# A change to a kernel

A Trainium2 kernel in Tile for eight cores. Each change is traced through the code before it is run; then its result is given, and at the end why.

## The inputs

From the reference program:

~~~python
kernel_name = 'mk_vit_tower_d1_tok_img768_r4_a41bc5'
~~~

The reference program's inputs, by name, type and shape, before any split over the cores:

~~~text
x: bfloat16 [16, 3, 96, 96]
L0_tok_conv_w: bfloat16 [192, 3, 16, 16]
L0_tok_conv_b: bfloat16 [192]
L0_tok_pos_table: bfloat16 [1024, 192]
L0_attn_w_in: bfloat16 [576, 192]
L0_attn_w_out: bfloat16 [192, 192]
L0_ffn_Wg: bfloat16 [128, 192]
L0_ffn_e_bias: bfloat16 [128]
L0_ffn_W_gate_up: bfloat16 [128, 192, 928]
L0_ffn_W_down: bfloat16 [128, 464, 192]
L0_ffn_Wsg: bfloat16 [192, 928]
L0_ffn_Wsu: bfloat16 [192, 928]
L0_ffn_Wsd: bfloat16 [928, 192]
~~~

## The kernel

This version passes the check below. Parts that the changes do not touch are left out, as marked.

~~~python
import contextlib
import numpy as np
import ml_dtypes
import concourse.bass as bass
from concourse import mybir
F32 = mybir.dt.float32
BF = mybir.dt.bfloat16
HF = mybir.dt.float16
I16 = mybir.dt.int16
I32 = mybir.dt.int32
ALU = mybir.AluOpType
ACT = mybir.ActivationFunctionType
AX = mybir.AxisListType
ALL8 = ("core_a", "core_b", "hbm")
NT = 6
CH = 96
T = 72
TP = 80
def input_shard_spec():
    return {"x": (ALL8, None, None, None)}
def _consts():
    bf = ml_dtypes.bfloat16
# ... lines 23 to 42 left out
def kernel(tc, ins, outs):
# ... lines 44 to 48 left out
    V, S, P, G, Q = nc.vector, nc.scalar, nc.tensor, nc.gpsimd, nc.sync
    with contextlib.ExitStack() as es:
        sb = es.enter_context(tc.sbuf_pool(name="sb", bufs=1))
        ev1 = sb.tile([1, 8, 4], F32, name="ev1")
        ev2 = sb.tile([1, 8], F32, name="ev2")
        ev3 = sb.tile([1, 8, 8], F32, name="ev3")
        ev4 = sb.tile([1, 8], F32, name="ev4")
        ev5 = sb.tile([1, 8], F32, name="ev5")
        ev6 = sb.tile([96, 8, 12], F32, name="ev6")
        ev7 = sb.tile([96, 8, 4], F32, name="ev7")
        x2all = sb.tile([128, 5, 192], BF, name="x2all")
        wpall = sb.tile([128, 8, 82], BF, name="wpall")
        wwall = sb.tile([128, 8, 80], BF, name="wwall")
        rcv = sb.tile([TP, 8, 192], BF, name="rcv")
        fin = sb.tile([36, 8, 2, 192], BF, name="fin")
        x = ins["x"]
        ptab = ins["L0_tok_pos_table"]
        wgu_d, wd_d = ins["L0_ffn_W_gate_up"], ins["L0_ffn_W_down"]
        xs = sb.tile([96, 12, 96], BF, name="xs")
        def load_x(eng, b, c, sft):
            eng.dma_start(out=xs[32 * c + sft:32 * c + 32:2, 6 * b:6 * b + 6, 0:96 - 8 * sft],
                          in_=x[b, c].rearrange("(f k) w -> k f w", k=16)[:, :, 8 * sft:96])
        posA = sb.tile([82, 192], BF, name="posA")
        posB = sb.tile([81, 192], BF, name="posB")
        def load_pos(eng, k):
            src = ptab[k * 512:k * 512 + 480, :].rearrange("(l r) c -> l r c", r=160)[:, 0:27, :]
            eng.dma_start(out=(posB if k else posA)[0:81, :], in_=src)
        man = tc.manual_schedule(engines={mybir.EngineType.PE, mybir.EngineType.Activation, mybir.EngineType.DVE, mybir.EngineType.Pool})
        man.__enter__()
        dum = sb.tile([1, 4], F32, name="dum")
        V.memset(dum[:], 0.0)
        wz = sb.tile([128, 512], BF, name="wz")
        V.memset(wz[:], 0.0)
        cw = sb.tile([96, 2, 768], BF, name="cw")
        ca = sb.tile([128, 128], BF, name="ca")
        cb = sb.tile([128, 632], BF, name="cb")
        win = sb.tile([96, 6, 192], BF, name="win")
        wout = sb.tile([96, 2, 192], BF, name="wout")
        Q.dma_start(out=cw[:], in_=ins["L0_tok_conv_w"].rearrange("(t p) c k q -> p t (c k q)", p=96))
        S.dma_start(out=ca[:], in_=ca_d[:, :])
        load_x(G, 0, 0, 0)
        load_x(S, 0, 1, 0)
        S.activation(out=dum[0:1, 2:3], in_=dum[0:1, 3:4], func=ACT.Sqrt)
        Q.dma_start(out=win[:], in_=ins["L0_attn_w_in"].rearrange("(p t) c -> p t c", t=6))
        load_x(G, 0, 0, 1)
        load_x(Q, 0, 1, 1)
        load_x(G, 0, 2, 0)
        load_x(Q, 1, 1, 0)
        load_x(G, 0, 2, 1)
        load_x(Q, 1, 1, 1)
        load_x(G, 1, 0, 0)
        load_x(Q, 1, 2, 0)
        load_x(G, 1, 0, 1)
        load_x(G, 1, 2, 1)
        Q.dma_start(out=cb[:], in_=cb_d[:, :])
        load_pos(G, 0)
        load_pos(Q, 1)
        Q.dma_start(out=posA[81:82, :], in_=ins["L0_tok_conv_b"].rearrange("(o c) -> o c", o=1))
        Q.dma_start(out=wout[:], in_=ins["L0_attn_w_out"].rearrange("(p t) c -> p t c", t=2))
        wg = sb.tile([128, 192], BF, name="wg")
        Q.dma_start(out=wg[:], in_=ins["L0_ffn_Wg"][:, :])
        ebias = sb.tile([T, 128], BF, name="ebias")
        Q.dma_start(out=ebias[:], in_=ins["L0_ffn_e_bias"].rearrange("(o c) -> o c", o=1).broadcast_to([T, 128]))
        jcol = sb.tile([128, NT], F32, name="jcol")
        pid = Q.partition_id()
        Q.dma_start(out=jcol[:], in_=jt_d[bass.ds(pid, 1)].rearrange("o p j -> (o p) j"))
        wsg = sb.tile([96, 2, 928], BF, name="wsg")
        Q.dma_start(out=wsg[:], in_=ins["L0_ffn_Wsg"].rearrange("(k p) f -> p k f", k=2))
        wsu = sb.tile([96, 2, 928], BF, name="wsu")
        Q.dma_start(out=wsu[:], in_=ins["L0_ffn_Wsu"].rearrange("(k p) f -> p k f", k=2))
        wsd = sb.tile([116, 4, 384], BF, name="wsd")
        Q.dma_start(out=wsd[:], in_=ins["L0_ffn_Wsd"].rearrange("(a p b) f -> p a (b f)", a=4, b=2))
        cc = es.enter_context(tc.collective(
            replica_groups=[list(range(8))],
            shared_outs=[ev1[:], ev2[:], ev3[:], ev4[:], ev5[:], ev6[:], ev7[:], x2all[:], wpall[:], wwall[:], rcv[:], fin[:]], sems=12))
        sems = list(cc.sems)
        def xchg(k, out, in_, **kw):
            inc = cc.remote_dma_broadcast_einops(out, in_, remote_sem=sems[k], **kw)
            return lambda: cc.wait_inc(sems[k], inc, acquire=[out])
        idb = ca[:]
        tri = cb[:, 0:128]
        oneb = cb[:, 128:256]
        rind = cb[0:8, 256:384]
        slot = cb[:, 384:480]
        iotae = cb[:, 480:481]
        oha = cb[0:82, 488:560]
        ohb = cb[0:81, 560:632]
        onef = sb.tile([1, 128], F32, name="onef")
        V.memset(onef[:], 1.0 / 127.0)
        o127 = sb.tile([1, 128], F32, name="o127")
        V.memset(o127[:], 127.0)
        n1024 = sb.tile([1, T], BF, name="n1024")
        V.memset(n1024[:], -1024.0)
        id1104 = sb.tile([T, T], BF, name="id1104")
        thr2 = sb.tile([128, 2], F32, name="thr2")
        V.memset(thr2[:, 0:1], 0.5)
        V.memset(thr2[:, 1:2], 96.5)
        eps5 = sb.tile([128, 1], F32, name="eps5")
        V.memset(eps5[:], 1e-5)
        vpad = sb.tile([96, 2, 2, 128], BF, name="vpad")
        V.memset(vpad[:], 0.0)
        apad = sb.tile([108, 4, 2, 64], BF, name="apad")
        V.memset(apad[:], 0.0)
        VM = sb.tile([128, 4, 384], BF, name="VM")
        V.memset(VM[:], 0.0)
        st1 = sb.tile([128, 4], F32, name="st1")
        V.memset(st1[:], 1e-8)
        st3 = sb.tile([128, 8], F32, name="st3")
        V.memset(st3[:], 3.0e38)
        x2b = sb.tile([TP, 192], BF, name="x2b")
        V.memset(x2b[:], 0.0)
        wp_ = sb.tile([128, 82], BF, name="wp_")
        V.memset(wp_[:], -1024.0)
        ww_ = sb.tile([128, 80], BF, name="ww_")
        V.memset(ww_[:], 0.0)
        oneT = sb.tile([128, T], F32, name="oneT")
        V.memset(oneT[:], 1.0)
        chs = sb.tile([T, 130], F32, name="chs")
        V.memset(chs[:], 3.0e38)
        idft = sb.tile([128, 128], F32, name="idft")
        G.tensor_copy(out=idft[:], in_=ca[:])
        idf = idft[:]
        hmt = sb.tile([96, 6], F32, name="hmt")
        G.tensor_copy(out=hmt[:], in_=cb[0:96, 481:487])
        with tc.psum_pool(name="psA", bufs=1) as ps:
            def ptile(shape, dt=F32, tag="tp", bufs=3):
                return ps.tile(shape, dt, tag=tag, bufs=bufs, name=tag)
            wps = ptile([128, 512], F32, "ht", 1)
            def heat(n, cols=256):
                for _ in range(n):
                    P.matmul(wps[:, 0:cols], lhsT=wz[:, 0:128], rhs=wz[:, 0:cols], start=True, stop=True)
            heat(7, 512)
            def colred(st, n, op, name):
                tp = ptile([n, 128], F32, "st", 2)
                P.transpose(tp[:], st, idf)
                r = sb.tile([n, 1], F32, name=name)
                V.tensor_reduce(out=r[:], in_=tp[:], op=op, axis=AX.X)
                return r
            def bcred(row, mul, f, op, name, n=8):
                o = ptile([128, n * f], F32, "st", 2)
                P.matmul(o[:], lhsT=mul[:], rhs=row, start=True, stop=True)
                g = sb.tile([128, f], F32, name=name)
                V.tensor_reduce(out=g[:], in_=o[:].rearrange("p (r f) -> p f r", r=n), op=op, axis=AX.X)
                return g
            def recip(a, n, name):
                r = sb.tile([128, n], F32, name=name)
                V.reciprocal(out=r[:], in_=a)
                return r
            cwp = sb.tile([96, 8, 2, 96], BF, name="cwp")
# ... lines 198 to 200 left out
            sw = sb.tile([128, 2], F32, name="sw")
            isw = sb.tile([128, 2], F32, name="isw")
            def wmax(i):
                tpw = ptile([1, 96], F32, "st", 2)
                P.transpose(tpw[:], wmx[:, i:i + 1], idf[0:96, 0:96])
                wm = sb.tile([1, 1], F32, name=f"wm{i}")
                V.tensor_reduce(out=wm[:], in_=tpw[:], op=ALU.max, axis=AX.X)
                return wm
            def wscale(i, wm):
                wb = ptile([128, 1], F32, "st", 2)
                P.matmul(wb[:], lhsT=onef[:], rhs=wm[:], start=True, stop=True)
                V.tensor_scalar(out=sw[:, i:i + 1], in0=wb[:], scalar1=1e-8 / 127.0, scalar2=None, op0=ALU.max)
                V.reciprocal(out=isw[:, i:i + 1], in_=sw[:, i:i + 1])
            wmx = sb.tile([96, 2], F32, name="wmx")
            V.tensor_reduce(out=wmx[:, 0:1], in_=win[:].rearrange("p a b -> p (a b)"), op=ALU.max, axis=AX.X, apply_absolute_value=True)
            cT = sb.tile([96, 8, 192], BF, name="cT")
            for g4 in range(2):
                tp = ptile([96, 4, 192], BF)
                for kk in range(4):
                    for t in range(2):
                        P.transpose(tp[:, kk, t * 96:t * 96 + 96], cwp[:, g4 * 4 + kk, t], idb[0:96, 0:96])
                (V.tensor_copy if g4 % 2 else S.copy)(out=cT[:, g4 * 4:g4 * 4 + 4, :], in_=tp[:])
            wraw = []
            for c in range(2):
                tp = ptile([96, 6, 96], BF)
                for t in range(6):
                    P.transpose(tp[:, t, :], win[:, t, c * 96:c * 96 + 96], idb[0:96, 0:96])
                wr = sb.tile([96, 576], BF, name=f"wraw{c}")
                S.copy(out=wr[:].rearrange("k (p t) -> k t p", t=6), in_=tp[:])
                wraw.append(wr)
                if c == 0:
                    wm0 = wmax(0)
            heat(2)
            wscale(0, wm0)
            heat(5)
            xsf = xs[:].rearrange("p r w -> p (r w)")
            hps = ptile([T, 192], F32, "mm", 2)
            for k in range(8):
                P.matmul(hps[:], lhsT=xsf[:, k::16], rhs=cT[:, k, :], start=(k == 0), stop=False)
            P.matmul(hps[:], lhsT=ohb, rhs=posB[:], start=False, stop=False)
            P.matmul(hps[:], lhsT=oha, rhs=posA[:], start=False, stop=True)
            wq = [sb.tile([96, 576], I16, name=f"wq{c}") for c in range(2)]
            wT = [sb.tile([96, 576], HF, name=f"wT{c}") for c in range(2)]
            V.tensor_scalar(out=wq[0][:], in0=wraw[0][:], scalar1=isw[0:96, 0:1], scalar2=None, op0=ALU.mult)
            S.activation(out=wq[1][:], in_=wraw[1][:], func=ACT.Copy, scale=isw[0:96, 0:1])
            V.tensor_copy(out=wT[0][:], in_=wq[0][:])
            V.tensor_scalar(out=st1[96:128, 0:3], in0=isw[96:128, 0:1].to_broadcast([32, 3]), scalar1=1e-8, scalar2=None, op0=ALU.mult)
            h0 = sb.tile([T, 192], F32, name="h0")
            st_ln = sb.tile([T, 6], F32, name="st_ln")
            mv_ln = sb.tile([T, 2], F32, name="mv_ln")
            V.bn_stats(out=st_ln[:], in_=hps[:])
            V.bn_aggr(out=mv_ln[:], in_=st_ln[:])
            sd_ln = sb.tile([T, 1], F32, name="sd_ln")
            S.activation(out=sd_ln[:], in_=mv_ln[:, 1:2], func=ACT.Sqrt, bias=eps5[0:T, :])
            xT = sb.tile([96, 2, T], F32, name="xT")
            xh = sb.tile([96, 2, T], HF, name="xh")
            xo = sb.tile([96, 2, T], HF, name="xo")
            heat(10)
            V.tensor_copy(out=wT[1][:], in_=wq[1][:])
            rs_ln = sb.tile([T, 1], F32, name="rs_ln")
            V.reciprocal(out=rs_ln[:], in_=sd_ln[:])
            xl = sb.tile([T, 192], F32, name="xl")
            V.tensor_scalar(out=xl[:], in0=hps[:], scalar1=mv_ln[:, 0:1], scalar2=rs_ln[:], op0=ALU.subtract, op1=ALU.mult)
            tpx = ptile([96, 2, T], F32)
            for c in range(2):
                P.transpose(tpx[:, c, :], xl[:, c * 96:c * 96 + 96], idf[0:T, 0:T])
            heat(2)
            V.tensor_copy(out=xh[:], in_=tpx[:])
            V.tensor_tensor(out=xo[:], in0=tpx[:], in1=xh[:], op=ALU.subtract)
            V.tensor_reduce(out=st1[0:96, 3:4], in_=tpx[:].rearrange("p a b -> p (a b)"), op=ALU.max, axis=AX.X, apply_absolute_value=True)
            S.copy(out=h0[:], in_=hps[:])
            S.copy(out=xT[:], in_=tpx[:])
            woq = sb.tile([96, 2, 2, 96], I16, name="woq")
            woT = sb.tile([96, 2, 192], BF, name="woT")
            qkq = ptile([96, 2, T], F32)
            qkk = ptile([96, 2, T], F32, "mm", 2)
            qkv = ptile([96, 2, T], F32, "mm", 2)
            for i, dst in enumerate((qkq, qkk, qkv)):
                for n, (c, xx) in enumerate(((0, xh), (1, xh), (0, xo), (1, xo))):
                    for t in range(2):
                        p0 = 96 * (2 * i + t)
                        P.matmul(dst[:, t, :], lhsT=wT[c][:, p0:p0 + 96], rhs=xx[:, c, :],
                                 start=(n == 0 and t == 0), stop=(n == 3), skip_group_check=True)
            tpo = ptile([96, 2, 2, 96], BF)
            for c in range(2):
                for t in range(2):
                    P.transpose(tpo[:, c, t, :], wout[:, t, c * 96:c * 96 + 96], idb[0:96, 0:96])
            S.activation(out=dum[0:1, 2:3], in_=sd_ln[0:1, 0:1], func=ACT.Exp, scale=0.0)
            wgT = sb.tile([96, 2, 128], F32, name="wgT")
            for i, dst in enumerate((qkq, qkk, qkv)):
                V.tensor_reduce(out=st1[0:96, i:i + 1], in_=dst[:].rearrange("p t n -> p (t n)"), op=ALU.max, axis=AX.X, apply_absolute_value=True)
            m1 = colred(st1[:], 4, ALU.max, "m1")
            e1 = ev1[:].rearrange("o r p -> o (r p)")
            w = xchg(0, e1, m1[:], repeat="R p f -> S f (R p)")
            V.tensor_reduce(out=wmx[:, 1:2], in_=wout[:].rearrange("p a b -> p (a b)"), op=ALU.max, axis=AX.X, apply_absolute_value=True)
            w4 = sb.tile([128, 1], F32, name="w4")
            V.tensor_scalar(out=w4[:], in0=sw[:, 0:1], scalar1=sw[:, 0:1], scalar2=0.25, op0=ALU.mult, op1=ALU.mult)
            r4 = recip(w4[:], 1, "r4")
            V.tensor_scalar(out=r4[:], in0=r4[:], scalar1=1e-8, scalar2=None, op0=ALU.mult)
            heat(9)
            w()
            g1 = bcred(e1, onef, 4, ALU.max, "g1")
            f1 = recip(g1[:], 4, "f1")
            tqs = [sb.tile([96, 2, T], I16, name=f"tq{i}") for i in range(3)]
            qm = sb.tile([96, 2, 2, 6, 36], BF, name="qm")
            tq0 = tqs[0][:].rearrange("p c (i n) -> p c i n", i=2)
            ki = sb.tile([96, 2, T], BF, name="ki")
            S.activation(out=tqs[1][:], in_=qkk[:], func=ACT.Copy, scale=f1[0:96, 1:2])
            V.tensor_scalar(out=tqs[0][:], in0=qkq[:], scalar1=f1[0:96, 0:1], scalar2=None, op0=ALU.mult)
            for h in range(3):
                V.tensor_scalar(out=qm[:, :, :, h, :], in0=tq0, scalar1=hmt[:, h:h + 1], scalar2=None, op0=ALU.mult)
            V.tensor_copy(out=ki[:], in_=tqs[1][:])
            S.activation(out=qm[:, :, :, 5, :], in_=tq0, func=ACT.Copy, scale=hmt[:, 5:6])
            for h in (3, 4):
                V.tensor_scalar(out=qm[:, :, :, h, :], in0=tq0, scalar1=hmt[:, h:h + 1], scalar2=None, op0=ALU.mult)
            S.activation(out=tqs[2][:], in_=qkv[:], func=ACT.Copy, scale=f1[0:96, 2:3])
            st2 = sb.tile([128, 1], F32, name="st2")
            V.tensor_scalar(out=st2[:], in0=f1[:, 0:1], scalar1=f1[:, 1:2], scalar2=r4[:], op0=ALU.mult, op1=ALU.mult)
            heat(12)
            sp = ptile([108, 8, 36], F32, "mm", 2)
            for t3 in range(2):
                for c in range(2):
                    for i in range(2):
                        P.matmul(sp[:, (c * 2 + i) * 2 + t3, :], lhsT=qm[:, c, i, 3 * t3:3 * t3 + 3, :].rearrange("p h n -> p (h n)"),
                                 rhs=ki[:, c, 36 * i:36 * i + 36], start=True, stop=True)
            V.tensor_reduce(out=st2[0:108, :], in_=sp[:].rearrange("p a b -> p (a b)"), op=ALU.max, axis=AX.X, apply_absolute_value=True)
            heat(3)
            m2 = colred(st2[:], 1, ALU.max, "m2")
            w = xchg(1, ev2[:], m2[:], repeat="R p f -> S p (R f)")
            for d in range(2):
                V.tensor_copy(out=vpad[:, :, :, 64 * d:64 * d + 36], in_=tqs[2][:].rearrange("p c (i n) -> p c i n", i=2))
            rowm = sb.tile([108, 8], F32, name="rowm")
            V.tensor_reduce(out=rowm[:], in_=sp[:], op=ALU.max, axis=AX.X)
            sqk = sb.tile([128, 1], F32, name="sqk")
# ... lines 335 to 349 left out
            ss = sb.tile([128, 1], F32, name="ss")
            S1 = sb.tile([108, 8, 36], I16, name="S1")
            Ex = sb.tile([108, 8, 36], F32, name="Ex")
            rmx = sb.tile([108, 8], I16, name="rmx")
            H = [slice(0, 4), slice(4, 8)]
# ... lines 355 to 357 left out
            V.tensor_tensor(out=S1[:, H[0]], in0=S1[:, H[0]], in1=rmx[:, H[0]].unsqueeze(2).to_broadcast([108, 4, 36]), op=ALU.subtract)
            S.activation(out=Ex[:, H[0]], in_=S1[:, H[0]], func=ACT.Exp, scale=ss[0:108, :])
            V.tensor_scalar(out=S1[:, H[1]], in0=sp[:, H[1]], scalar1=f2[0:108, :], scalar2=None, op0=ALU.mult)
            V.tensor_tensor(out=S1[:, H[1]], in0=S1[:, H[1]], in1=rmx[:, H[1]].unsqueeze(2).to_broadcast([108, 4, 36]), op=ALU.subtract)
            S.activation(out=Ex[:, H[1]], in_=S1[:, H[1]], func=ACT.Exp, scale=ss[0:108, :])
            heat(16)
            for hf in H:
                V.tensor_reduce(out=st3[0:108, hf], in_=Ex[:, hf], op=ALU.add, axis=AX.X)
            m3 = colred(st3[:], 8, ALU.min, "m3")
            heat(5)
            e3 = ev3[:].rearrange("o r p -> o (r p)")
            w = xchg(2, e3, m3[:], repeat="R p f -> S f (R p)")
            rs = sb.tile([108, 8], F32, name="rs")
            V.reciprocal(out=rs[:], in_=st3[0:108, :])
            V.tensor_tensor(out=Ex[:], in0=Ex[:], in1=rs[:].unsqueeze(2).to_broadcast([108, 8, 36]), op=ALU.mult)
            wscale(1, wm1)
            s1v = sb.tile([128, 1], F32, name="s1v")
# ... lines 375 to 377 left out
            heat(4)
            w()
            f3 = bcred(e3, o127, 1, ALU.min, "f3", 64)
            tp = ptile([128, 4, 108], BF)
            aT = sb.tile([128, 4, 108], BF, name="aT")
            st4 = sb.tile([128, 1], F32, name="st4")
            heat(5)
            for q2 in range(2):
                V.tensor_scalar(out=apad[:, 2 * q2:2 * q2 + 2, :, 0:36], in0=Ex[:, 4 * q2:4 * q2 + 4].rearrange("p (b t) k -> p b t k", t=2),
                                scalar1=f3[0:108, :], scalar2=128.0, op0=ALU.mult, op1=ALU.add)
                for b in (2 * q2, 2 * q2 + 1):
                    P.transpose(tp[:, b, :], apad[:, b].rearrange("p t k -> p (t k)"), idb[0:108, 0:108])
            V.tensor_scalar(out=st4[:], in0=f3[:], scalar1=rv8[:], scalar2=None, op0=ALU.mult)
            V.tensor_scalar(out=aT[:], in0=tp[:], scalar1=-128.0, scalar2=None, op0=ALU.add)
            heat(4)
            cp = ptile([96, 2, T], F32, "mm", 2)
            for c in range(2):
                for i in range(2):
                    for h in range(3):
                        P.matmul(cp[:, c, 36 * i:36 * i + 36], lhsT=VM[:, c * 2 + i, h * 96:h * 96 + 96],
                                 rhs=aT[:, c * 2 + i, h * 36:h * 36 + 36], start=(h == 0), stop=(h == 2))
            V.tensor_reduce(out=st4[0:96, :], in_=cp[:].rearrange("p a b -> p (a b)"), op=ALU.max, axis=AX.X, apply_absolute_value=True)
            heat(4)
            m4 = colred(st4[:], 1, ALU.max, "m4")
            w = xchg(3, ev4[:], m4[:], repeat="R p f -> S p (R f)")
            V.tensor_scalar(out=woq[:], in0=tpo[:], scalar1=isw[0:96, 1:2], scalar2=None, op0=ALU.mult)
            V.tensor_copy(out=woT[:].rearrange("k c (p t) -> k c t p", t=2), in_=woq[:])
            sa = recip(f3[:], 1, "sa")
            sav = sb.tile([128, 1], F32, name="sav")
            V.tensor_scalar(out=sav[:], in0=sa[:], scalar1=s1v[:], scalar2=sw[:, 1:2], op0=ALU.mult, op1=ALU.mult)
            rav = recip(sav[:], 1, "rav")
            V.tensor_scalar(out=rav[:], in0=rav[:], scalar1=1e-8, scalar2=None, op0=ALU.mult)
            heat(10)
            w()
            g4 = bcred(ev4[:], onef, 1, ALU.max, "g4")
            f4 = recip(g4[:], 1, "f4")
            ct = sb.tile([96, 2, T], I16, name="ct")
            V.tensor_scalar(out=ct[:], in0=cp[:], scalar1=f4[0:96, :], scalar2=None, op0=ALU.mult)
            ci = sb.tile([96, 2, T], BF, name="ci")
            V.tensor_copy(out=ci[:], in_=ct[:])
            st5 = sb.tile([128, 1], F32, name="st5")
            V.tensor_scalar(out=st5[:], in0=f4[:], scalar1=rav[:], scalar2=None, op0=ALU.mult)
            S.activation(out=dum[0:1, 0:1], in_=f4[0:1, :], func=ACT.Sqrt)
            heat(9)
            yp = ptile([96, 2, T], F32, "mm", 2)
            for t in range(2):
                for c in range(2):
                    P.matmul(yp[:, t, :], lhsT=woT[:, c, t * 96:t * 96 + 96], rhs=ci[:, c, :], start=(c == 0), stop=(c == 1))
            V.tensor_reduce(out=st5[0:96, :], in_=yp[:].rearrange("p a b -> p (a b)"), op=ALU.max, axis=AX.X, apply_absolute_value=True)
            heat(4)
            m5 = colred(st5[:], 1, ALU.max, "m5")
            w = xchg(4, ev5[:], m5[:], repeat="R p f -> S p (R f)")
            sco = sb.tile([128, 1], F32, name="sco")
            V.tensor_scalar(out=sco[:], in0=g4[:], scalar1=sav[:], scalar2=None, op0=ALU.mult)
            xq = sb.tile([96, 2, T], F32, name="xq")
            xqh = sb.tile([96, 2, T], I16, name="xqh")
            V.tensor_scalar(out=xqh[:], in0=xT[:], scalar1=f1[0:96, 3:4], scalar2=None, op0=ALU.mult)
            V.tensor_scalar(out=xq[:], in0=xqh[:], scalar1=g1[0:96, 3:4], scalar2=None, op0=ALU.mult)
            wgm = sb.tile([128, 6], F32, name="wgm")
            V.bn_stats(out=wgm[:], in_=wg[:])
            wgv = sb.tile([128, 2], F32, name="wgv")
            V.bn_aggr(out=wgv[:], in_=wgm[:])
            wgc = sb.tile([128, 192], F32, name="wgc")
            V.tensor_scalar(out=wgc[:], in0=wg[:], scalar1=wgv[:, 0:1], scalar2=None, op0=ALU.subtract)
            heat(10)
            w()
            g5 = bcred(ev5[:], onef, 1, ALU.max, "g5")
            f5 = recip(g5[:], 1, "f5")
            sy = sb.tile([128, 1], F32, name="sy")
            r = sb.tile([96, 2, T], F32, name="r")
            yq = sb.tile([96, 2, T], I16, name="yq")
            V.tensor_scalar(out=yq[:], in0=yp[:], scalar1=f5[0:96, :], scalar2=None, op0=ALU.mult)
            V.tensor_scalar(out=sy[:], in0=g5[:], scalar1=sco[:], scalar2=None, op0=ALU.mult)
            V.tensor_scalar(out=r[:], in0=yq[:], scalar1=sy[0:96, :], scalar2=None, op0=ALU.mult)
            V.tensor_tensor(out=r[:], in0=r[:], in1=xq[:], op=ALU.add)
            tpg = ptile([96, 2, 128], F32)
            for k in range(2):
                P.transpose(tpg[:, k, :], wgc[:, 96 * k:96 * k + 96], idf)
            S.copy(out=wgT[:], in_=tpg[:])
            st6 = sb.tile([96, 12], F32, name="st6")
            for c in range(2):
                V.bn_stats(out=st6[:, 6 * c:6 * c + 6], in_=r[:, c, :])
            w = xchg(5, ev6[:], st6[:], repeat="R p f -> S p R f")
            st7 = sb.tile([96, 4], F32, name="st7")
            V.tensor_reduce(out=st7[:, 0:2], in_=r[:], op=ALU.max, axis=AX.X)
            V.tensor_reduce(out=st7[:, 2:4], in_=r[:], op=ALU.min, axis=AX.X)
            w7 = xchg(11, ev7[:], st7[:], repeat="R p f -> S p R f")
            w()
            mv = sb.tile([96, 2, 2], F32, name="mv")
            for c in range(2):
                V.bn_aggr(out=mv[:, c, :], in_=ev6[:, :, 6 * c:6 * c + 6])
            rs6 = sb.tile([96, 2], F32, name="rs6")
            sd6 = sb.tile([96, 2], F32, name="sd6")
            S.activation(out=sd6[:], in_=mv[:, :, 1], func=ACT.Sqrt, bias=eps5[0:96, :])
            w7()
            gx = sb.tile([96, 2], F32, name="gx")
            V.tensor_reduce(out=gx[:], in_=ev7[:, :, 0:2].rearrange("p r f -> p f r"), op=ALU.max, axis=AX.X)
            gn = sb.tile([96, 2], F32, name="gn")
            V.tensor_reduce(out=gn[:], in_=ev7[:, :, 2:4].rearrange("p r f -> p f r"), op=ALU.min, axis=AX.X)
            V.tensor_tensor(out=gx[:], in0=gx[:], in1=mv[:, :, 0], op=ALU.subtract)
            V.tensor_tensor(out=gn[:], in0=mv[:, :, 0], in1=gn[:], op=ALU.subtract)
            V.tensor_tensor(out=gx[:], in0=gx[:], in1=gn[:], op=ALU.max)
            V.reciprocal(out=rs6[:], in_=sd6[:])
            gs = sb.tile([96, 2], F32, name="gs")
            V.tensor_tensor(out=gs[:], in0=gx[:], in1=rs6[:], op=ALU.mult)
            heat(24)
            tp7 = ptile([1, 2, 96], F32, "st", 2)
            for c in range(2):
                P.transpose(tp7[:, c, :], gs[:, c:c + 1], idf[0:96, 0:96])
            rn = sb.tile([96, 2, T], F32, name="rn")
            V.tensor_scalar(out=rn[:, 0], in0=r[:, 0], scalar1=mv[:, 0, 0:1], scalar2=rs6[:, 0:1], op0=ALU.subtract, op1=ALU.mult)
            m7 = sb.tile([1, 1], F32, name="m7")
            V.tensor_reduce(out=m7[:], in_=tp7[:].rearrange("o c p -> o (c p)"), op=ALU.max, axis=AX.X)
            heat(3)
            b7 = ptile([128, 1], F32, "st", 2)
            P.matmul(b7[:], lhsT=onef[:], rhs=m7[:], start=True, stop=True)
            V.tensor_scalar(out=rn[:, 1], in0=r[:, 1], scalar1=mv[:, 1, 0:1], scalar2=rs6[:, 1:2], op0=ALU.subtract, op1=ALU.mult)
            heat(8)
            s7 = sb.tile([128, 1], F32, name="s7")
            V.tensor_scalar(out=s7[:], in0=b7[:], scalar1=1e-8 / 127.0, scalar2=None, op0=ALU.max)
            f7 = recip(s7[:], 1, "f7")
            rnh = sb.tile([96, 2, T], I16, name="rnh")
            V.tensor_scalar(out=rnh[:], in0=rn[:], scalar1=f7[0:96, :], scalar2=None, op0=ALU.mult)
            rq = sb.tile([96, 2, T], BF, name="rq")
            V.tensor_copy(out=rq[:], in_=rnh[:])
            hp = ptile([T, 192], F32, "mm", 2)
            for c in range(2):
                P.matmul(hp[:, 96 * c:96 * c + 96], lhsT=rq[:, c, :], rhs=idb[0:96, 0:96], start=True, stop=True)
            h1 = sb.tile([T, 192], F32, name="h1")
            V.scalar_tensor_tensor(out=h1[:], in0=hp[:], scalar=s7[0:T, :], in1=h0[:], op0=ALU.mult, op1=ALU.add)
            heat(3)
            tph = ptile([96, 2, T], F32)
            for k in range(2):
                P.transpose(tph[:, k, :], h1[:, 96 * k:96 * k + 96], idf[0:T, 0:T])
            st_l2 = sb.tile([T, 6], F32, name="st_l2")
            V.bn_stats(out=st_l2[:], in_=h1[:])
            mv_l2 = sb.tile([T, 2], F32, name="mv_l2")
            V.bn_aggr(out=mv_l2[:], in_=st_l2[:])
            sd_l2 = sb.tile([T, 1], F32, name="sd_l2")
            S.activation(out=sd_l2[:], in_=mv_l2[:, 1:2], func=ACT.Sqrt, bias=eps5[0:T, :])
            S.activation(out=dum[0:1, 0:1], in_=sd_l2[0:1, :], func=ACT.Sigmoid)
            h1T = sb.tile([96, 2, T], F32, name="h1T")
            V.tensor_copy(out=h1T[:], in_=tph[:])
            rs_l2 = sb.tile([T, 1], F32, name="rs_l2")
            V.reciprocal(out=rs_l2[:], in_=sd_l2[:])
            heat(5)
            lp = ptile([T, 128], F32, "mm", 2)
            for k in range(2):
                P.matmul(lp[:], lhsT=h1T[:, k, :], rhs=wgT[:, k, :], start=(k == 0), stop=(k == 1))
            V.tensor_scalar(out=x2b[0:T, :], in0=h1[:], scalar1=mv_l2[:, 0:1], scalar2=rs_l2[:], op0=ALU.subtract, op1=ALU.mult)
            heat(3)
            wx2 = xchg(6, x2all[:], x2b[:], repeat="R (t q) c -> S (R q) t c", sizes={"q": 16})
            tp = ptile([96, 2, T], BF)
            for k in range(2):
                P.transpose(tp[:, k, :], x2b[0:T, 96 * k:96 * k + 96], idb[0:T, 0:T])
            sig = sb.tile([T, 128], F32, name="sig")
            S.activation(out=sig[:], in_=lp[:], func=ACT.Sigmoid, scale=rs_l2[:])
            x2Tb = sb.tile([96, 2, T], BF, name="x2Tb")
            S.copy(out=x2Tb[:], in_=tp[:])
            big = ptile([128, T], F32, "st", 2)
            P.matmul(big[:], lhsT=oneb[0:1, :], rhs=n1024[:], start=True, stop=False)
            heat(7)
            sint = sb.tile([116, 8, T], BF, name="sint")
            sgp, sup = [None, None], [None, None]
            def sh_gu(hf):
                gp = ptile([116, 4, CH], F32)
                up = ptile([116, 4, CH], F32)
                for w_, dst in ((wsg, gp), (wsu, up)):
                    for m in range(4):
                        st = (2 * hf + m // 2) * 232 + m % 2
                        for k in range(2):
                            P.matmul(dst[:, m, 0:T], lhsT=w_[:, k, st:st + 231:2], rhs=x2Tb[:, k, :], start=(k == 0), stop=(k == 1))
                sgp[hf], sup[hf] = gp, up
            def sh_act(hf):
                sg = sb.tile([116, 4, T], BF, name=f"ssg{hf}")
                S.activation(out=sg[:], in_=sgp[hf][:, :, 0:T], func=ACT.Silu)
                return sg
            G.tensor_scalar(out=id1104[:], in0=idb[0:T, 0:T], scalar1=1104.0, scalar2=None, op0=ALU.mult)
            S.activation(out=dum[0:1, 1:2], in_=sig[0:1, 0:1], func=ACT.Silu)
            V.tensor_tensor(out=chs[:, 0:128], in0=sig[:], in1=ebias[:], op=ALU.add)
            mx8 = sb.tile([T, 8], F32, name="mx8")
            V.max(out=mx8[:], in_=chs[:])
            rep = sb.tile([T, 130], F32, name="rep")
            V.match_replace(out=rep[:], in_to_replace=mx8[:], in_values=chs[:], imm_value=-3.0e38)
            msk = sb.tile([T, 128], BF, name="msk")
            V.tensor_tensor(out=msk[:], in0=rep[:, 0:128], in1=chs[:, 0:128], op=ALU.not_equal)
            sh_gu(0)
# ... lines 565 to 567 left out
            cs = sb.tile([128, T], F32, name="cs")
            V.tensor_tensor_scan(out=cs[:], data0=oneT[:], data1=tpm[:], initial=0.0, op0=ALU.mult, op1=ALU.add)
            V.tensor_tensor(out=wp_[:, 0:T], in0=cs[:], in1=big[:], op=ALU.min)
            G.tensor_copy(out=wp_[:, 80:81], in_=cs[:, T - 1:T])
            wpo = xchg(7, wpall[:], wp_[:], repeat="R p f -> S p R f")
            sg0 = sh_act(0)
            wsel = sb.tile([T, 128], F32, name="wsel")
            wsum = sb.tile([T, 1], F32, name="wsum")
            V.scalar_tensor_tensor(out=wsel[:], in0=sig[:], scalar=1.0, in1=msk[:], op0=ALU.mult, op1=ALU.mult, accum_out=wsum[:])
            V.tensor_scalar(out=wsum[:], in0=wsum[:], scalar1=1e-20, scalar2=None, op0=ALU.add)
            V.reciprocal(out=wsum[:], in_=wsum[:])
            wselb = sb.tile([T, 128], BF, name="wselb")
            V.tensor_scalar(out=wselb[:], in0=wsel[:], scalar1=wsum[:], scalar2=2.5, op0=ALU.mult, op1=ALU.mult)
# ... lines 581 to 590 left out
            hsh = sb.tile([T, 192], F32, name="hsh")
            wpo()
            cnt = wpall[:, :, 80]
            tot = sb.tile([128, 1], F32, name="tot")
            V.tensor_reduce(out=tot[:], in_=cnt, op=ALU.add, axis=AX.X)
            ab = sb.tile([128, 2], BF, name="ab")
            V.tensor_tensor(out=ab[:], in0=tot[:].to_broadcast([128, 2]), in1=thr2[:], op=ALU.is_gt)
# ... lines 598 to 603 left out
            inc = sb.tile([128, 8], F32, name="inc")
            V.tensor_tensor_scan(out=inc[:], data0=oneT[:, 0:8], data1=cnt, initial=0.0, op0=ALU.mult, op1=ALU.add)
            idx = sb.tile([128, 2], F32, name="idx")
            V.tensor_tensor(out=idx[:], in0=ip[:], in1=ab[:], op=ALU.mult)
            ysh = ptile([T, 192], F32, "mm", 2)
            def ysh_mm(ms):
                for m in ms:
                    P.matmul(ysh[:], lhsT=sint[:, m, :], rhs=wsd[:, m // 2, 192 * (m % 2):192 * (m % 2) + 192], start=(m == 0), stop=(m == 7))
            ysh_mm(range(3))
            sel = sb.tile([128, 2, NT], BF, name="sel")
# ... lines 614 to 616 left out
            off = sb.tile([128, 8], BF, name="off")
            V.tensor_tensor(out=off[:], in0=inc[:], in1=cnt, op=ALU.subtract)
            s2 = sb.tile([128, 2, NT], BF, name="s2")
            V.tensor_tensor(out=s2[:, 0, :], in0=sel[:, 0, :], in1=sel[:, 1, :], op=ALU.add)
            V.tensor_scalar(out=s2[:, 1, :], in0=sel[:, 1, :], scalar1=-96.0, scalar2=None, op0=ALU.mult)
            ei = sb.tile([1, NT], I32, name="ei")
            V.tensor_copy(out=ei[:], in_=ntp[:, 2:2 + NT])
            nti = sb.tile([1, 2], F32, name="nti")
            V.tensor_copy(out=nti[:], in_=ntp[:, 0:2])
            nt_i = sb.tile([1, 1], I32, name="nt_i")
            V.tensor_tensor(out=nt_i[:], in0=nti[:, 0:1], in1=nti[:, 1:2], op=ALU.add)
            wgu, wdn = [], []
            def load_w(e, a, b, halves=1):
                n = 928 // halves
                for f0 in range(0, 928, n):
                    Q.dma_start(out=a[:, :, f0:f0 + n], in_=wgu_d[bass.ds(e, 1)].rearrange("o (k p) f -> p (o k) f", k=2)[:, :, f0:f0 + n])
                Q.dma_start(out=b[:], in_=wd_d[bass.ds(e, 1)].rearrange("o (a p b) f -> p (o a) (b f)", a=2, b=2))
            for j in range(NT):
                a = sb.tile([96, 2, 928], BF, name=f"wgu{j}")
                b = sb.tile([116, 2, 384], BF, name=f"wdn{j}")
# ... lines 637 to 641 left out
            wmr0 = sb.tile([128, 5, 8, 16], BF, name="wmr0")
# ... lines 643 to 645 left out
            wmr1 = sb.tile([128, 5, 8, 16], BF, name="wmr1")
# ... lines 647 to 650 left out
            offs = sb.tile([8, NT], BF, name="offs")
            V.tensor_copy(out=offs[:], in_=op_[:])
            pcp = ptile([128, 5, NT], F32, "st", 2)
            pc = sb.tile([128, 5, NT], F32, name="pc")
            pw = sb.tile([128, 5, NT], F32, name="pw")
# ... lines 656 to 666 left out
            def tl(nm, shape, dt, j):
                k = (nm, min(j, NT - 1))
                if k not in tiles:
                    tiles[k] = sb.tile(shape, dt, name=f"{nm}{k[1]}")
                return tiles[k]
            pcx = sb.tile([128, 5, 1], F32, name="pcx")
            pwx = sb.tile([128, 5, 1], F32, name="pwx")
            def cols(j):
                return (pc, pw, j) if j < NT else (pcx, pwx, 0)
            def mk_O(j):
                O = tl("O", [128, 5, CH], BF, j)
                pc_, _, c = cols(j)
                if j == 0:
                    for t in range(5):
                        V.tensor_scalar(out=O[:, t, :], in0=slot, scalar1=pc[:, t, j:j + 1], scalar2=None, op0=ALU.is_equal)
                else:
                    V.tensor_tensor(out=O[:], in0=slot.unsqueeze(1).to_broadcast([128, 5, CH]),
                                    in1=pc_[:, :, c:c + 1].to_broadcast([128, 5, CH]), op=ALU.is_equal)
                st_[j] = {"O": O}
            def mk_D(j):
                D = tl("D", [128, 5, 128], BF, j)
                _, pw_, c = cols(j)
                V.tensor_tensor(out=D[:], in0=idb.unsqueeze(1).to_broadcast([128, 5, 128]),
                                in1=pw_[:, :, c:c + 1].to_broadcast([128, 5, 128]), op=ALU.mult)
                st_[j]["D"] = D
# ... lines 692 to 694 left out
            def gather_mm(j, xg):
                O = st_[j]["O"]
                for t in range(5):
                    for k in range(2):
                        P.matmul(xg[:, 96 * k:96 * k + 96], lhsT=x2all[:, t, 96 * k:96 * k + 96], rhs=O[:, t, :], start=(t == 0 and k == 0), stop=(t == 4),
                                 skip_group_check=True)
                xgs = tl("xgs", [96, 2, CH], BF, j)
                V.tensor_copy(out=xgs[:].rearrange("p a b -> p (a b)"), in_=xg[:])
                st_[j].update(xgs=xgs)
            heat(1)
            V.tensor_tensor(out=hsh[:], in0=ysh[:], in1=h1[:], op=ALU.add)
            V.tensor_copy(out=pw[:], in_=pcw[:])
            gather_mm(0, g0p)
            heat(7)
        with tc.psum_pool(name="psB", bufs=1) as ps:
            def ptile(shape, dt, tag, bufs=1):
                return ps.tile(shape, dt, tag=tag, bufs=bufs, name=tag)
            acc = [ptile([128, 512], F32, f"acc{i}") for i in range(2)]
            def gather(j):
                gather_mm(j, ptile([96, 192], F32, "xg"))
            def transp(j):
                O, D = st_[j]["O"], st_[j]["D"]
                OT = tl("OT", [CH, 5, 128], BF, j)
                ota = ptile([CH, 512], F32, "ot")
                for t in range(4):
                    P.matmul(ota[:, 128 * t:128 * t + 128], lhsT=O[:, t, :], rhs=D[:, t, :], start=(t == 0), stop=True, skip_group_check=True)
                otb = st_[j]["ub"][0:CH, 384:512]
                P.matmul(otb, lhsT=O[:, 4, :], rhs=D[:, 4, :], start=True, stop=True, skip_group_check=True)
                S.copy(out=OT[:, 0:4, :].rearrange("p a b -> p (a b)"), in_=ota[:])
                S.copy(out=OT[:, 4, :], in_=otb)
                st_[j]["OT"] = OT
            def gateup(j):
# ... lines 727 to 736 left out
                sg = tl("sg", [116, 4, CH], BF, j)
                S.activation(out=sg[:], in_=gp[:], func=ACT.Silu)
                it = tl("it", [116, 4, CH], BF, j)
                V.tensor_tensor(out=it[:], in0=up, in1=sg[:], op=ALU.mult)
                st_[j]["it"] = it
            def down(j):
                it = st_[j]["it"]
                yp = ptile([CH, 200], F32, "y", 2)
                for m in range(4):
                    P.matmul(yp[:, 0:192], lhsT=it[:, m, :], rhs=wdn[j][:, m // 2, 192 * (m % 2):192 * (m % 2) + 192], start=(m == 0), stop=(m == 3))
                ys = tl("ys", [CH, 192], BF, j)
                S.copy(out=ys[:], in_=yp[:, 0:192])
                st_[j]["ys"] = ys
            def combine(j):
                OT, ys = st_[j]["OT"], st_[j]["ys"]
                for t, b, o, c0, c1 in ((0, 0, 0, 0, 192), (1, 0, 192, 0, 192), (2, 0, 384, 0, 128), (2, 1, 0, 128, 192), (3, 1, 64, 0, 192), (4, 1, 256, 0, 192)):
                    P.matmul(acc[b][:, o:o + c1 - c0], lhsT=OT[:, t, :], rhs=ys[:, c0:c1], start=(j == 0 and o == 0), stop=True,
                             skip_group_check=True)
            NS = NT - 1
# ... lines 756 to 769 left out
            part = sb.tile([128, 5, 192], BF, name="part")
            pf = part[:].rearrange("p a b -> p (a b)")
            def acc_out():
                V.tensor_copy(out=pf[:, 0:512], in_=acc[0][:])
                S.copy(out=pf[:, 512:960], in_=acc[1][:, 0:448])
# ... lines 775 to 777 left out
            with tc.If(nreg > 8 * NS):
                def round_(j):
                    gather(j)
                    gateup(j)
                    transp(j)
                    down(j)
                    combine(j)
                round_(NS)
                jcx = sb.tile([128, 1], F32, name="jcx")
                V.tensor_copy(out=jcx[:], in_=jcol[:, NS:NS + 1])
                with tc.For_i(8 * NT, nreg, 8):
                    NX = 1
                    V.tensor_scalar(out=jcx[:], in0=jcx[:], scalar1=8.0, scalar2=None, op0=ALU.add)
                    xsel = sb.tile([128, 2, 1], BF, name="xsel")
                    V.tensor_tensor(out=xsel[:, :, 0], in0=jcx[:].to_broadcast([128, 2]), in1=idx[:], op=ALU.is_equal)
# ... lines 793 to 795 left out
                    xei = sb.tile([1, NX], I32, name="xei")
                    V.tensor_copy(out=xei[:], in_=xep[:])
                    xs2 = sb.tile([128, 2, NX], BF, name="xs2")
                    V.tensor_tensor(out=xs2[:, 0, :], in0=xsel[:, 0, :], in1=xsel[:, 1, :], op=ALU.add)
                    V.tensor_scalar(out=xs2[:, 1, :], in0=xsel[:, 1, :], scalar1=-96.0, scalar2=None, op0=ALU.mult)
                    xop = ptile([8, NX], F32, "ot")
                    P.matmul(xop[:], lhsT=off[:], rhs=xs2[:, 0, :], start=True, stop=False)
                    P.matmul(xop[:], lhsT=oneb[:, 0:8], rhs=xs2[:, 1, :], start=False, stop=True)
                    xoffs = sb.tile([8, NX], BF, name="xoffs")
# ... lines 805 to 830 left out
            ob = sb.tile([T, 192], BF, name="ob")
            V.tensor_tensor(out=ob[:], in0=fp[0:T, :], in1=hsh[:], op=ALU.add)
            w = xchg(10, fin[:], ob[:], repeat="R (p e) f -> S p R e f", sizes={"e": 2})
            w()
# ... lines 835 to 837 left out
~~~

## The check

Each version is built for the chip and then run in the instruction-level simulator with its race detector on. The run must end, and the outputs must be finite and agree with the reference within bounds. A version can fail by a data race, a semaphore race, a deadlock, NaN or inf, wrong values, a read of memory that it has not written, or a refusal by the build. The simulator fills memory that was never written with NaN and refuses most reads of bytes that still belong to an earlier tile. Tile gives a tile its slot at its first write; tiles of one tag take their slots in the order in which the code first writes them, while other ready work may be reordered; a deadlock over slots is found when the kernel is built.

## Change 1, to the kernel above

~~~diff
--- before.py
+++ after.py
@@ -88,7 +88,7 @@
         S.dma_start(out=ca[:], in_=ca_d[:, :])
         load_x(G, 0, 0, 0)
         load_x(S, 0, 1, 0)
-        S.activation(out=dum[0:1, 2:3], in_=dum[0:1, 3:4], func=ACT.Sqrt)
+        S.activation(out=dum[0:1, 2:3], in_=dum[0:1, 3:4], func=ACT.Exp)
         Q.dma_start(out=win[:], in_=ins["L0_attn_w_in"].rearrange("(p t) c -> p t c", t=6))
         load_x(G, 0, 0, 1)
         load_x(Q, 0, 1, 1)
@@ -143,8 +143,6 @@
         thr2 = sb.tile([128, 2], F32, name="thr2")
         V.memset(thr2[:, 0:1], 0.5)
         V.memset(thr2[:, 1:2], 96.5)
-        eps5 = sb.tile([128, 1], F32, name="eps5")
-        V.memset(eps5[:], 1e-5)
         vpad = sb.tile([96, 2, 2, 128], BF, name="vpad")
         V.memset(vpad[:], 0.0)
         apad = sb.tile([108, 4, 2, 64], BF, name="apad")
@@ -250,15 +248,13 @@
             mv_ln = sb.tile([T, 2], F32, name="mv_ln")
             V.bn_stats(out=st_ln[:], in_=hps[:])
             V.bn_aggr(out=mv_ln[:], in_=st_ln[:])
-            sd_ln = sb.tile([T, 1], F32, name="sd_ln")
-            S.activation(out=sd_ln[:], in_=mv_ln[:, 1:2], func=ACT.Sqrt, bias=eps5[0:T, :])
+            rs_ln = sb.tile([T, 1], F32, name="rs_ln")
+            G.tensor_scalar(out=rs_ln[:], in0=mv_ln[:, 1:2], scalar1=1e-5, scalar2=-0.5, op0=ALU.add, op1=ALU.pow)
             xT = sb.tile([96, 2, T], F32, name="xT")
             xh = sb.tile([96, 2, T], HF, name="xh")
             xo = sb.tile([96, 2, T], HF, name="xo")
             heat(10)
             V.tensor_copy(out=wT[1][:], in_=wq[1][:])
-            rs_ln = sb.tile([T, 1], F32, name="rs_ln")
-            V.reciprocal(out=rs_ln[:], in_=sd_ln[:])
             xl = sb.tile([T, 192], F32, name="xl")
             V.tensor_scalar(out=xl[:], in0=hps[:], scalar1=mv_ln[:, 0:1], scalar2=rs_ln[:], op0=ALU.subtract, op1=ALU.mult)
             tpx = ptile([96, 2, T], F32)
@@ -285,7 +281,6 @@
             for c in range(2):
                 for t in range(2):
                     P.transpose(tpo[:, c, t, :], wout[:, t, c * 96:c * 96 + 96], idb[0:96, 0:96])
-            S.activation(out=dum[0:1, 2:3], in_=sd_ln[0:1, 0:1], func=ACT.Exp, scale=0.0)
             wgT = sb.tile([96, 2, 128], F32, name="wgT")
             for i, dst in enumerate((qkq, qkk, qkv)):
                 V.tensor_reduce(out=st1[0:96, i:i + 1], in_=dst[:].rearrange("p t n -> p (t n)"), op=ALU.max, axis=AX.X, apply_absolute_value=True)
@@ -417,7 +412,7 @@
             V.tensor_copy(out=ci[:], in_=ct[:])
             st5 = sb.tile([128, 1], F32, name="st5")
             V.tensor_scalar(out=st5[:], in0=f4[:], scalar1=rav[:], scalar2=None, op0=ALU.mult)
-            S.activation(out=dum[0:1, 0:1], in_=f4[0:1, :], func=ACT.Sqrt)
+            S.activation(out=dum[0:1, 0:1], in_=f4[0:1, :], func=ACT.Sigmoid)
             heat(9)
             yp = ptile([96, 2, T], F32, "mm", 2)
             for t in range(2):
@@ -467,8 +462,7 @@
             for c in range(2):
                 V.bn_aggr(out=mv[:, c, :], in_=ev6[:, :, 6 * c:6 * c + 6])
             rs6 = sb.tile([96, 2], F32, name="rs6")
-            sd6 = sb.tile([96, 2], F32, name="sd6")
-            S.activation(out=sd6[:], in_=mv[:, :, 1], func=ACT.Sqrt, bias=eps5[0:96, :])
+            G.tensor_scalar(out=rs6[:], in0=mv[:, :, 1], scalar1=1e-5, scalar2=-0.5, op0=ALU.add, op1=ALU.pow)
             w7()
             gx = sb.tile([96, 2], F32, name="gx")
             V.tensor_reduce(out=gx[:], in_=ev7[:, :, 0:2].rearrange("p r f -> p f r"), op=ALU.max, axis=AX.X)
@@ -477,7 +471,6 @@
             V.tensor_tensor(out=gx[:], in0=gx[:], in1=mv[:, :, 0], op=ALU.subtract)
             V.tensor_tensor(out=gn[:], in0=mv[:, :, 0], in1=gn[:], op=ALU.subtract)
             V.tensor_tensor(out=gx[:], in0=gx[:], in1=gn[:], op=ALU.max)
-            V.reciprocal(out=rs6[:], in_=sd6[:])
             gs = sb.tile([96, 2], F32, name="gs")
             V.tensor_tensor(out=gs[:], in0=gx[:], in1=rs6[:], op=ALU.mult)
             heat(24)
@@ -513,13 +506,10 @@
             V.bn_stats(out=st_l2[:], in_=h1[:])
             mv_l2 = sb.tile([T, 2], F32, name="mv_l2")
             V.bn_aggr(out=mv_l2[:], in_=st_l2[:])
-            sd_l2 = sb.tile([T, 1], F32, name="sd_l2")
-            S.activation(out=sd_l2[:], in_=mv_l2[:, 1:2], func=ACT.Sqrt, bias=eps5[0:T, :])
-            S.activation(out=dum[0:1, 0:1], in_=sd_l2[0:1, :], func=ACT.Sigmoid)
+            rs_l2 = sb.tile([T, 1], F32, name="rs_l2")
+            G.tensor_scalar(out=rs_l2[:], in0=mv_l2[:, 1:2], scalar1=1e-5, scalar2=-0.5, op0=ALU.add, op1=ALU.pow)
             h1T = sb.tile([96, 2, T], F32, name="h1T")
             V.tensor_copy(out=h1T[:], in_=tph[:])
-            rs_l2 = sb.tile([T, 1], F32, name="rs_l2")
-            V.reciprocal(out=rs_l2[:], in_=sd_l2[:])
             heat(5)
             lp = ptile([T, 128], F32, "mm", 2)
             for k in range(2):
~~~

### Trace

1. Hunks, in the diff's order.
   - (a) The early dummy activation on `dum[0:1, 3:4]` becomes `Exp` instead of `Sqrt`.
   - (b) The tile `eps5` [128,1] F32 and its memset go.
   - (c) `sd_ln` goes. `rs_ln` [T,1] is now declared earlier and written by `G.tensor_scalar` with add 1e-5 then pow -0.5 from `mv_ln[:, 1:2]`. The `V.reciprocal` goes.
   - (d) The dummy `Exp` reading `sd_ln` goes.
   - (e) The dummy on `f4[0:1, :]` becomes `Sigmoid`.
   - (f) `sd6` and its `Sqrt` go. `rs6` [96,2] is written by a Pool add/pow from `mv[:, :, 1]`.
   - (g) The `V.reciprocal` into `rs6` goes.
   - (h) `sd_l2`, its `Sqrt` and the dummy `Sigmoid` go. `rs_l2` is written by a Pool add/pow from `mv_l2[:, 1:2]`, and its reciprocal goes.
   - No PSUM tag, bank, semaphore index or exchange changes.

2. Hunk (a). `S.activation(out=dum[0:1, 2:3], in_=dum[0:1, 3:4], func=ACT.Exp)` reads column 3. `V.memset(dum[:], 0.0)` writes all four columns before it, so the bytes exist, and exp(0) is 1. `dum` is an ordinary tracked tile, so the cross-engine dependency gets its wait. No printed line takes a result from `dum`; its columns are only outputs of these warm-ups and the input here. The change therefore acts only on which table set is active.

3. Tables. Could an activation now run with the wrong set loaded, because preloads moved? The ScalarE page of the Trainium skill says a function missing from the active set gives wrong results without a fault, but also that a back-end pass puts a load before every activation that needs one. So the preloads decide time, not value. The printed real functions that remain are Copy, Exp, Sigmoid and Silu. `sig` still calls `ACT.Sigmoid` itself, and `Ex` still calls `ACT.Exp` itself. Removing (d) and the dummy of (h) costs no data.

4. Hunk (b). Who still names `eps5`? The printed uses were three: `bias=eps5[0:T, :]` for `sd_ln`, `bias=eps5[0:96, :]` for `sd6`, and `bias=eps5[0:T, :]` for `sd_l2`. All three lines are deleted. Omitted lines could in principle name it, but nothing printed suggests a fourth square root. SBUF shrinks by this tile and the three `sd` tiles.

5. Names `sd_ln`, `sd6`, `sd_l2`. `sd_ln` was read by the activation's consumer `V.reciprocal(out=rs_ln...)` and by the dummy in (d); both are gone. `sd6` was read by the reciprocal in (g), gone. `sd_l2` was read by the dummy Sigmoid and the reciprocal, both gone. Each is cleanly removed from the printed code.

6. Hunk (c), operands. `mv_ln` is `sb.tile([T, 2], F32)`, and `rs_ln` is `sb.tile([T, 1], F32)`. Both are in SBUF, so the rule that GpSimd cannot reach PSUM is not touched; `hps`, which is in PSUM, stays read by `V.bn_stats` and the VectorE `xl` line. The shapes match: [72,1] in, [72,1] out, starting at partition 0. The scalars are two immediates. `id1104` already shows `G.tensor_scalar` with an immediate scalar1 on this engine. Is `pow` legal on Pool? The Trainium skill does not say. The operation is named by the ALU enum and used in the ordinary two-op form with fp32 on both sides, so no dtype or accumulation check is in sight; this remains a residual uncertainty.

7. Hunk (c), values. `bn_aggr` puts mean in column 0 and variance in column 1: the old code took `mv_ln[:, 1:2]` through sqrt with bias 1e-5 and inverted it. New: (v + 1e-5)^(-0.5), the same function. The base is at least about 1e-5 since a variance is non-negative, so the largest output is about 316. No zero base, no NaN. The old route went through a spline square root with a loose ulp budget, so the new value should be no further from the reference. A last-bit difference may flip an int16 rounding step or a routing near-tie, the same sort of noise as the old path had.

8. Hunk (c), order. Writers: `V.bn_aggr(out=mv_ln[:]...)` then Pool `rs_ln`, then `xl` on VectorE with `scalar2=rs_ln[:]`. Between them VectorE runs only `V.tensor_copy(out=wT[1][:], in_=wq[1][:])`. Does VectorE wait for Pool while Pool waits for a later VectorE instruction? Pool's instruction needs only `bn_aggr`, which is before it in VectorE order. The earlier `G` calls are the `load_x` and `load_pos` DMAs plus `idft` (needs `ca`) and `hmt` (needs `cb`), none of which depends on later VectorE work. The two engine orders agree with the program, and the producer precedes each consumer. The manual schedule fixes order on the four engines; the dependencies on these tiles are still tracked, as every existing cross-engine pair in this region relies on.

9. Shared port. VectorE and GpSimd share a port pair. The SBUF page gives it as an exclusive lock held for one instruction, so a conflict delays and ends; the Pool op waits for semaphores before it executes, and holds nothing needed by the producer. No hang arises there.

10. Hunk (e). `f4` is [128,1] from `recip(g4[:], 1, "f4")`, written before the dummy. `Sigmoid` of a positive finite number lies in [0.5, 1]. The old sqrt had the same input and output. Between it and `sig`, the printed ScalarE line is `S.copy(out=wgT...)`, available in any set.

11. Hunk (f), operands. `mv[:, :, 1]` of [96,2,2] is [96,2] with step 2 elements; `rs6` is [96,2] contiguous. Counts: 2 elements per partition on each side. The 8-byte step is within the element-addressing a Pool access takes. The loop writes `mv[:, 0, :]` and `mv[:, 1, :]` for c = 0, 1 before, so column 1 of both c is present. Nothing unwritten is read.

12. Hunk (f), order and exchange. Pool's `rs6` waits on both `bn_aggr`, which wait on `w()` for exchange 5. Exchange 11 (`w7`) was issued before `w()`. If Pool is the engine issuing the broadcasts, could the new instruction hold back an exchange that a peer needs before exchange 5 completes? Exchanges 5 and 11 are both already ahead of `rs6` in program order; the next is 6, which depends on `x2b`, after `rs6`. So every core sends 5 and 11 before it stops at `rs6`. No cycle across cores.

13. Hunk (g), readers. `gs` (`in1=rs6[:]`), `rn[:, 0]` (`scalar2=rs6[:, 0:1]`) and `rn[:, 1]` come after the write in program order, all on VectorE and each tracked against the Pool producer. `rs6` has now a single writer, so there is no second write to race with. `mv` is not rewritten, so the Pool read has no later overwrite.

14. Hunk (h). `rs_l2` is [72,1], written from `mv_l2[:, 1:2]` after `V.bn_aggr(out=mv_l2[:]...)`. Readers: `x2b` on VectorE (`scalar2=rs_l2[:]`) and `sig` on ScalarE (`scale=rs_l2[:]`). Both follow. `h1T` on VectorE needs only `tph`. Exchange 6 comes after `x2b`, so Pool reaches it after `rs_l2` is done. Pool's later `id1104` is unaffected. The Pool caveat about stale bytes concerns a next Pool instruction reading another core's partitions; no Pool instruction reads `rs_ln`, `rs6` or `rs_l2`.

15. Weighing. The deciding instructions are printed. Removed tiles have no printed reader left, each new write precedes its readers, and the operands are SBUF fp32 with matching shapes. The riskiest new access is the Pool write of `rs6`, read by `V.tensor_tensor(out=gs[:], in0=gx[:], in1=rs6[:], op=ALU.mult)`; its order is a tracked tile dependency, and `mv` is complete by the two `bn_aggr` before it. The remaining doubt is a refusal of `pow` on Pool, then a rounding shift. The forecast is a pass.

Verdict before the run: it passes the check (chance of passing: 88 in 100).

### Result

The version was refused by the build.

~~~text
AssertionError: tensor_scalar on nc.gpsimd: op0=add and op1=pow must each be one of bypass, add, subtract, mult, max, min, is_equal, is_gt, is_ge, is_le, is_lt, the Pool engine's TENSOR_SCALAR op set (neuron-cc: NCC_IXCG966 "Instruction engine check failed (Pool)"; a bit-vector op pair is a Vector-engine-only form there, NCC_IBIR766). not_equal and the bit-vector ops run on nc.vector.tensor_scalar; divide, pow, mod and abs_max on neither engine's tensor_scalar
~~~

## Why change 1 failed

Another version passed the same check. Against the failing version:

~~~diff
--- before.py
+++ after.py
@@ -140,6 +140,8 @@
         n1024 = sb.tile([1, T], BF, name="n1024")
         V.memset(n1024[:], -1024.0)
         id1104 = sb.tile([T, T], BF, name="id1104")
+        nhalf = sb.tile([128, 2], F32, name="nhalf")
+        V.memset(nhalf[:], -0.5)
         thr2 = sb.tile([128, 2], F32, name="thr2")
         V.memset(thr2[:, 0:1], 0.5)
         V.memset(thr2[:, 1:2], 96.5)
@@ -249,7 +251,8 @@
             V.bn_stats(out=st_ln[:], in_=hps[:])
             V.bn_aggr(out=mv_ln[:], in_=st_ln[:])
             rs_ln = sb.tile([T, 1], F32, name="rs_ln")
-            G.tensor_scalar(out=rs_ln[:], in0=mv_ln[:, 1:2], scalar1=1e-5, scalar2=-0.5, op0=ALU.add, op1=ALU.pow)
+            G.tensor_scalar(out=rs_ln[:], in0=mv_ln[:, 1:2], scalar1=1e-5, scalar2=None, op0=ALU.add)
+            G.tensor_tensor(out=rs_ln[:], in0=rs_ln[:], in1=nhalf[0:T, 0:1], op=ALU.pow)
             xT = sb.tile([96, 2, T], F32, name="xT")
             xh = sb.tile([96, 2, T], HF, name="xh")
             xo = sb.tile([96, 2, T], HF, name="xo")
@@ -462,7 +465,8 @@
             for c in range(2):
                 V.bn_aggr(out=mv[:, c, :], in_=ev6[:, :, 6 * c:6 * c + 6])
             rs6 = sb.tile([96, 2], F32, name="rs6")
-            G.tensor_scalar(out=rs6[:], in0=mv[:, :, 1], scalar1=1e-5, scalar2=-0.5, op0=ALU.add, op1=ALU.pow)
+            G.tensor_scalar(out=rs6[:], in0=mv[:, :, 1], scalar1=1e-5, scalar2=None, op0=ALU.add)
+            G.tensor_tensor(out=rs6[:], in0=rs6[:], in1=nhalf[0:96, 0:2], op=ALU.pow)
             w7()
             gx = sb.tile([96, 2], F32, name="gx")
             V.tensor_reduce(out=gx[:], in_=ev7[:, :, 0:2].rearrange("p r f -> p f r"), op=ALU.max, axis=AX.X)
@@ -507,7 +511,8 @@
             mv_l2 = sb.tile([T, 2], F32, name="mv_l2")
             V.bn_aggr(out=mv_l2[:], in_=st_l2[:])
             rs_l2 = sb.tile([T, 1], F32, name="rs_l2")
-            G.tensor_scalar(out=rs_l2[:], in0=mv_l2[:, 1:2], scalar1=1e-5, scalar2=-0.5, op0=ALU.add, op1=ALU.pow)
+            G.tensor_scalar(out=rs_l2[:], in0=mv_l2[:, 1:2], scalar1=1e-5, scalar2=None, op0=ALU.add)
+            G.tensor_tensor(out=rs_l2[:], in0=rs_l2[:], in1=nhalf[0:T, 0:1], op=ALU.pow)
             h1T = sb.tile([96, 2, T], F32, name="h1T")
             V.tensor_copy(out=h1T[:], in_=tph[:])
             heat(5)
~~~

The build stops on a rule about which ops the instruction accepts, before any ordering or value matters. The rule comes from the message: each op of a `tensor_scalar` on `nc.gpsimd` must be one of bypass, add, subtract, mult, max, min, is_equal, is_gt, is_ge, is_le, is_lt. The change writes `op0=ALU.add, op1=ALU.pow` on `G`. `add` is in the set and `pow` is not, so the assertion fires. Three lines have this form, those writing `rs_ln`, `rs6` and `rs_l2`. The message does not say which one; likely the `rs_ln` line, the first in program order. The message adds that `pow` runs on neither engine's `tensor_scalar`, so moving the line to `V` would not have helped.

All three changed pairs of the repair remove the fault. Pool's `tensor_scalar` keeps only the add, with `scalar2=None`, and `pow` moves into a `G.tensor_tensor` whose exponent is a tile, `nhalf`, filled by `V.memset(nhalf[:], -0.5)`. This cures the refusal rather than hiding it: the illegal form is gone, and (v + 1e-5)^(-0.5) is still computed.

The kernel before the change was safe because it took `ACT.Sqrt` with bias `eps5` on ScalarE and then `V.reciprocal`.

On a chip. The build refuses this version, so no program exists and nothing reaches a chip.

The trace in hindsight. Step 6 went wrong. It asked "Is `pow` legal on Pool?" and then went on because "the operation is named by the ALU enum and used in the ordinary two-op form". Membership of the enum was taken as support by this engine's instruction, and `id1104` was offered as a precedent although it shows only `mult`. The step kept `pow` as a residual uncertainty, but treated the absence of a known rule as a reason to expect acceptance.

The printed code gave a warning, not a proof: `pow` stands in no printed line of the kernel before the change, and that kernel took every printed reciprocal square root the long way. The exact op set is printed in the message.

Step 15 named the refusal as the remaining doubt yet forecast a pass, and it called the Pool write of `rs6` the riskiest new access because of its order, while the fault was the op that all three Pool lines share. Step 14 said that no Pool instruction reads `rs_ln`, `rs6` or `rs_l2`; that holds for the failing version, but in the repair the Pool `tensor_tensor` reads each in place. It reads the same partitions that the add wrote, from the same start.

To carry over. When a change moves arithmetic to a `tensor_scalar` on Pool, check each of `op0` and `op1` against that engine's op set for that instruction; an op's presence in the ALU enum, or another op on the same engine, does not show that it is allowed.
